# A change to a kernel

A Trainium2 kernel in raw Bass. Each change is traced through the code before it is run; then its result is given, and at the end why.

## The inputs

The reference program's inputs, by name, type and shape:

~~~text
x: float32 [12500, 64]
src: int32 [400000]
dst: int32 [400000]
edge_attr_32: float32 [400000, 32]
L0_gnn_W1: float32 [96, 64]
L0_gnn_b1: float32 [64]
L0_gnn_g1: float32 [64]
L0_gnn_be1: float32 [64]
L0_gnn_W2: float32 [64, 64]
L0_gnn_b2: float32 [64]
L0_gnn_Wu: float32 [128, 64]
L0_gnn_bu: float32 [64]
L0_gnn_gn: float32 [64]
L0_gnn_bn: float32 [64]
L1_gnn_W1: float32 [64, 256]
L1_gnn_b1: float32 [256]
L1_gnn_W2: float32 [256, 64]
L1_gnn_b2: float32 [64]
~~~

## The kernel

This version passes the check below. Parts that the changes do not touch are left out, as marked.

~~~python
import concourse.bass as bass
from concourse import mybir
from contextlib import ExitStack
def build_gnn(nc, x, src, dst, src_rows, dst_rows, dst_heads, head_cols, edge_quads, W1, b1, g1, be1, W2, b2, Wu, bu, gn, bn, M1, c1, M2, c2, out):
    f32, bf16, i32, i16 = mybir.dt.float32, mybir.dt.bfloat16, mybir.dt.int32, mybir.dt.int16
    ALU = mybir.AluOpType
    ACT = mybir.ActivationFunctionType
    X = mybir.AxisListType.X
    EPS = 1e-5
    N, F = x.shape
    ED = W1.shape[0] - F
    BLOCKS, BC = src.shape[1], src.shape[2]
# ... lines 13 to 15 left out
    WIN = 40
    WINDOWS = -(-N // WIN)
    H = M1.shape[1]
    HS = H // 128
    TP = max(t for t in range(1, 129) if N % t == 0)
    T = N // TP
    Q = 4
    CH = 20 if T % 20 == 0 else Q
    CHUNKS = T // CH
    BQ = CH // Q
# ... lines 26 to 30 left out
    NT = -(-N // 128)
    TILES = NT
    DUOS = -(-TILES // 2)
# ... lines 34 to 37 left out
    PARTS = T // UC
    SHARE = 20
    TE = 2 * SHARE
    TL = T - TE
# ... lines 42 to 44 left out
    KC = COLS // 125
    KP = COLS // CHUNKS
    GP = 8
    GPS = 64 // GP
    GW = 128
    assert EB == 8 * 128 and COLS == 125 * KC and (HEAD * KC) % HQ == 0 and COLS % CHUNKS == 0 and TILES == 2 * DUOS
    assert T % UC == 0 and UC % 2 == 0 and FIRST_FREE[-1] < BLOCKS
    assert CHUNKS == BQ and NT <= 98 and 4 * T <= 512 and (BLOCKS - 1) * BC < COLS <= BLOCKS * BC
    assert BC % 4 == 0 and T % CH == 0 and CH % Q == 0 and F == 64 and ED == 32 and TP * Q <= 512
    ctx = ExitStack()
    with ctx:
        def sb(name, shape, dt=f32):
            return ctx.enter_context(nc.sbuf_tensor(name, shape, dt))
        def region(name, size):
            left = [sb(name, [128, size // 4]), 0]
            def view(shape, dt=f32):
                count = 1
                for n in shape[1:]:
                    count *= n
                words = (count * (2 if dt == bf16 else 4) + 3) // 4
                part = left[0][0:shape[0], left[1]:left[1] + words]
                left[1] += words
                assert left[1] <= size // 4, (name, left[1] * 4, size)
                if dt != f32:
                    part = part.bitcast(dt)[:, 0:count]
                if len(shape) > 2:
                    names = "abcd"[:len(shape) - 1]
                    part = part.rearrange(f"p ({' '.join(names)}) -> p {' '.join(names)}",
                                          **{k: n for k, n in zip(names[:-1], shape[1:-1])})
                return part
# ... lines 75 to 77 left out
        def sem(name):
            return ctx.enter_context(nc.semaphore(name))
# ... lines 80 to 82 left out
        xtab = nc.dram_tensor("residual_rows", (N, F), f32, kind="Internal").ap()
        ktab = nc.dram_tensor("source_keys", (E + SLOTS,), f32, kind="Internal").ap()
        etab = nc.dram_tensor("stored_counts_early", (TILES, 2, 128, GW * SHARE), bf16, kind="Internal").ap()
        ltab = nc.dram_tensor("stored_counts_late", (TILES, 128, GW * TL), bf16, kind="Internal").ap()
        cT = sb("cT", [128, N + GW])
# ... lines 88 to 97 left out
        ioh = sb("ioh", [128, 2 * T], bf16)
# ... lines 99 to 109 left out
        m1 = sb("m1", [2 * F, H])
        twin = sb("twin", [128, F])
        c2col = sb("c2col", [128, 1])
        m2 = sb("m2", [128, HS, F])
        gcol = sb("gcol", [128, 2])
        b2col = sb("b2col", [128, 1])
        c1col = sb("c1col", [128, HS])
# ... lines 117 to 119 left out
        ident = sb("ident", [128, 128])
# ... lines 121 to 124 left out
        stat = sb("stat", [TP, 4, CH])
# ... lines 126 to 130 left out
        XB = T * F * 4
        UPD = XB + 5 * CH * F * 4 + 2 * Q * TP * 4
        SETUP = UPD + Q * F * 4
        room = max(SETUP + 4 * (COLS + 1) + 2 * COLS + 2 + 3 * 4 * KP + 1024, XB + 3 * HS * Q * TP * 4,
                   UPD + Q * F * 4 + GW * T * 2, XB + 64384)
        view, again = region("node_buffers", room)
        xs = view([TP, T, F])
        xc = view([TP, CH, F])
        sqc = view([TP, CH, F])
        prow = view([TP, CH, F])
        cols = view([128, 2, Q * TP])
        hpad = view([TP, CH, 2 * F])
        b1q = view([1, Q, F])
# ... lines 144 to 147 left out
        ioh_i = view([128, 2 * T], i32)
        again(XB)
        zn = view([128, UN, BC, F])
        sq = view([128, UN, BC, F])
        msgT = view([128, 2, PAIRS * 128])
        hT = view([128, 2, PAIRS * 128])
        msg = view([128, 2, BC, F])
        STAGES = 3
        stage = view([128, STAGES, 2 * GP * T], bf16)
        PAIR_SLOTS = 4
        low_hot = view([128, PAIR_SLOTS, GP, 128], bf16)
        high_hot = view([128, PAIR_SLOTS, GP, 2 * T], bf16)
        early_counts = [None, view([128, GW * SHARE], bf16)]
        again(XB)
        HB = 3
        hid = view([128, HB, HS, Q * TP])
        feat = view([128, 2, Q * TP])
        again()
# ... lines 166 to 171 stand in the diff
        xu = view([TP, UC, F])
        upd = view([TP, UC, F])
        xuc = view([TP, UC, F])
        xsq = view([TP, UC, F])
        hrow = view([TP, UC, F])
        rest = view([TP, UC, F])
        staged_parts = view([TP, UC, 3, F], bf16)
        buq = view([1, UC // 2, F])
        early_counts[0] = view([128, GW * SHARE], bf16)
        again(XB)
        again(SETUP)
        dst_n1 = view([128, COLS + 1], i32)
        relc = view([128, COLS], bf16)
        part_i = view([128, KP], i32)
# ... lines 186 to 190 left out
        eq23 = [view([128, COLS], bf16) for _ in range(2)]
# ... lines 192 to 194 left out
        view, again = region("edge_buffers", max(3 * F * T * 2, 2 * 4 * BLOCKS * BC + 12 * 1024))
# ... lines 196 to 218 left out
        ps = ctx.enter_context(nc.psum_tensor("ps", [128, 8, 512], f32))
        zp, tp, mp, ag = ([ps[:, 2 * k + i, :] for i in range(2)] for k in range(4))
        x_t = x.rearrange("(t p) f -> p t f", p=TP)
        out_t = out.rearrange("(t p) f -> p t f", p=TP)
        ptab_t = ptab.rearrange("(t p) f -> p t f", p=TP)
        xtab_t = xtab.rearrange("(t p) f -> p t f", p=TP)
# ... lines 225 to 230 left out
        def wait(eng, semaphore, value):
            if not isinstance(value, int) or value > 0:
                eng.wait_ge(semaphore, value)
# ... lines 234 to 245 left out
        def rstd_step(v, k, total, y, t, result=None):
            if k == 0:
                return v.tensor_scalar(total, total, 1.0 / F, EPS, ALU.mult, ALU.add)
            if k == 1:
                return v.tensor_scalar(t.bitcast(i32), total.bitcast(i32), 1, None, ALU.logical_shift_right)
            if k == 2:
                return v.tensor_scalar(y.bitcast(i32), t.bitcast(i32), -1.0, float(0x5F3759DF), ALU.mult, ALU.add)
# ... lines 253 to 256 left out
            return v.scalar_tensor_tensor(y if result is None or k + 1 < RSTD else result, t, 1.5, y, ALU.add, ALU.mult)
# ... lines 258 to 264 left out
        s_x = [sem(f"x_loaded{g}") for g in range(CHUNKS)]
# ... lines 266 to 304 left out
        with nc.Block() as block:
            @block.sync
            def _(sp):
                def load_x(g):
                    sp.dma_start(xs[:, g * CH:(g + 1) * CH, :], x_t[:, g * CH:(g + 1) * CH, :]).then_inc(s_x[g], 16)
# ... lines 310 to 318 left out
                for k in range(2):
                    sp.dma_start(m1[k * F:(k + 1) * F, :], M1).then_inc(s_w, 16)
                sp.dma_start(c2col[0:F, :], c2.unsqueeze(1)).then_inc(s_w, 16)
                sp.dma_start(m2[:, :, :], M2.rearrange("(h p) f -> p h f", p=128)).then_inc(s_w, 16)
                for h in range(HS):
                    sp.dma_start(c1col[:, h:h + 1], c1[h * 128:(h + 1) * 128].unsqueeze(1)).then_inc(s_w, 16)
# ... lines 325 to 334 left out
                for g in range(2, CHUNKS):
# ... lines 336 to 342 left out
                for g in range(CHUNKS):
                    for q in range(BQ):
                        wait(sp, s_prc, BQ * g + q + 1)
                        sp.dma_start(ptab_t[:, g * CH + q * Q:g * CH + (q + 1) * Q, :],
                                     prow[:, q * Q:(q + 1) * Q, :]).then_inc(s_ps[q], 16)
# ... lines 348 to 354 left out
                for q in range(BQ):
                    sp.wait_ge(s_ps[q], 16 * CHUNKS)
                sp.wait_ge(s_pst, 16 * CHUNKS)
                sp.wait_ge(s_pz, 16)
            @block.gpsimd
            def _(pool):
# ... lines 361 to 399 left out
            def _(v):
                v.memset(w2d[:, :], 0.0).then_inc(s_const, 1)
                v.memset(c2col[:, :], 0.0).then_inc(s_const, 1)
# ... lines 403 to 405 left out
                v.memset(cT[:, N:N + GW], 0.0).then_inc(s_const, 1)
# ... lines 407 to 409 left out
                v.tensor_scalar(ident[:, :], iot[:, :], 0.0, None, ALU.is_equal).then_inc(s_const, 1)
# ... lines 411 to 416 left out
                def chunk(g):
                    v.wait_ge(s_x[g], 16)
                    xg = xs[:, g * CH:(g + 1) * CH, :]
                    v.tensor_reduce(stat[:, 0, :], xg, X, ALU.add).then_inc(s_norm, 1)
# ... lines 421 to 426 left out
                    v.tensor_reduce(stat[:, 2, :], sqc[:, :, :], X, ALU.add).then_inc(s_norm, 1)
# ... lines 428 to 431 left out
                def weights():
                    v.wait_ge(s_w, WL)
                    for k, (lo, w) in enumerate(((F, w1n[F:2 * F, :]), (0, b1r[:, :]))
                                              + tuple((i * ED, w1e[i * ED:(i + 1) * ED, i * F:(i + 1) * F]) for i in range(4))):
                        m = wmean[lo:lo + w.shape[0], k:k + 1]
                        v.tensor_reduce(m, w, X, ALU.add).then_inc(s_dstep, 1)
# ... lines 438 to 442 left out
                    v.tensor_copy(b1q[:, :, :], per_tile(b1r[:, :], Q)).then_inc(s_b1, 1)
# ... lines 444 to 469 left out
                def column_keys():
# ... lines 471 to 473 left out
                    for w in range(HEAD):
                        v.tensor_scalar(node[:, w, :], head_k[:, :], float(w), None, ALU.add).then_inc(s_hk, 1)
                    v.wait_ge(s_hk, 1 + HEAD)
                    v.tensor_scalar(node_hi[:, :, :], node[:, :, :], 1.0 / 128, -63.5 / 128, ALU.mult, ALU.add).then_inc(s_hk, 1)
                    v.wait_ge(s_hk, 2 + HEAD)
                    v.tensor_scalar(node_hi[:, :, :], node_hi[:, :, :], float(3 << 22), float(3 << 22),
                                    ALU.add, ALU.subtract).then_inc(s_hk, 1)
                    v.wait_ge(s_hk, 3 + HEAD)
                    v.scalar_tensor_tensor(key_lo[:, :].rearrange("p (w k) -> p w k", w=HEAD), node_hi[:, :, :], -128.0,
                                           node[:, :, :], ALU.mult, ALU.add).then_inc(s_hk, 1)
# ... lines 484 to 527 left out
                for k, least in ((1, HEAD), (3, WIN), (4, SLOTS // 2 + 1)):
                    v.tensor_scalar(worst[:, k:k + 1], worst[:, k:k + 1], 1.0 - least, None, ALU.add).then_inc(s_test, 1)
# ... lines 530 to 540 left out
            def _(a):
                def square(g):
                    wait(a, s_cen, 2 * g + 1)
                    a.activation(sqc[:, :, :], xc[:, :, :], ACT.Square).then_inc(s_sqd, 1)
                def relu(g):
                    wait(a, s_cen, 2 * g + 2)
                    wait(a, s_tr, BQ * g)
                    a.activation(hpad[:, :, F:2 * F], xc[:, :, :], ACT.Relu).then_inc(s_pad, 1)
                def columns(g, q):
                    wait(a, s_tr, BQ * g + q + 1)
                    wait(a, s_cT, BQ * g + max(q - 1, 0))
                    wait(a, s_pr, BQ * g + max(q - 1, 0))
                    a.activation(cols[:, q % 2, :], tp[q % 2][:, 0:Q * TP], ACT.Copy).then_inc(s_cp, 1)
                def table_rows(g, q):
                    wait(a, s_pr, BQ * g + q + 1)
                    wait(a, s_ps[q], 16 * g)
                    a.activation(prow[:, q * Q:(q + 1) * Q, :],
                                 mp[q % 2][0:TP, 0:Q * F].rearrange("p (t f) -> p t f", t=Q),
                                 ACT.Copy).then_inc(s_prc, 1)
                def step(g):
                    last = g - 1
                    for q in range(BQ):
                        if q == min(2, BQ - 1) and g < CHUNKS:
                            square(g)
                        if g > 0:
                            columns(last, q)
                            if q:
                                table_rows(last, q - 1)
                    if g > 0:
                        table_rows(last, BQ - 1)
                    if g < CHUNKS:
                        relu(g)
                a.wait_ge(s_const, 15)
                for g in range(CHUNKS + 1):
                    step(g)
            @block.tensor
            def _(pe):
# ... lines 578 to 580 left out
                def turn(g, q):
                    wait(pe, s_cp, BQ * g + max(q - 1, 0))
                    for t in range(Q):
                        mm = pe.transpose(tp[q % 2][:, t * TP:(t + 1) * TP], hpad[:, q * Q + t, :],
                                          ident[0:TP, 0:TP])
                    mm.then_inc(s_tr, 1)
                def column_counts(w):
                    pe.wait_ge(s_eq, w + 1)
                    for k in range(KC):
                        mm = pe.matmul(zp[1][0:125, w * KC + k:w * KC + k + 1], eqs[w % 4][:, k * 125:(k + 1) * 125],
                                       one_col[:, :], start=True, stop=True)
                    mm.then_inc(s_cnt, 1)
                def column_products(i):
                    last = HEAD * KC // HQ - 1
                    pe.wait_ge(s_hoh, 3 * i + 3)
                    for q in range(HQ):
                        mm = pe.matmul(zp[0][:, 0:NT], hol[:, i % 2, q // 2, :, q % 2], hoh[:, i % 2, q // 2, :, q % 2],
                                       start=(i == 0 and q == 0), stop=(i == last and q == HQ - 1))
                    mm.then_inc(s_hist, 1)
# ... lines 600 to 604 left out
                def chunk(g):
                    wait(pe, s_pad, g + 1)
                    turn(g, 0)
                    for q in range(BQ):
# ... lines 609 to 614 left out
                        for t in range(Q):
                            mm = pe.matmul(mp[q % 2][0:TP, t * F:(t + 1) * F], cols[F:2 * F, q % 2, t * TP:(t + 1) * TP],
                                           w1n[F:2 * F, :], start=False, stop=(t == Q - 1))
                        mm.then_inc(s_pr, 1)
# ... lines 619 to 633 left out
                pe.transpose(ag[0][0:1, 0:128], worst[:, 6:7], ident[:, :]).then_inc(s_wt, 1)
        def gather_column(pool, table, half, j, c, done):
            pool.indirect_dma_start(
                out=gat[:, j, c, :], out_offset=None, in_=table[:, :],
                in_offset=bass.IndirectOffsetOnAxis(ap=idx[:, half, j, c:c + 1], axis=0)).then_inc(done, 16)
# ... lines 639 to 641 left out
        def edge_products(pe, j, o=None):
            o = zp[0] if o is None else o
            for k in range(QUADS):
                mm = pe.matmul(o[:, k * 4 * F:(k + 1) * 4 * F], ea[:, j, k, :], w1e[:, :], start=True, stop=True)
            return mm
        def transposes(pe, j, o=None):
            o = tp[0] if o is None else o
            for k in range(PAIRS):
                mm = pe.transpose(o[:, k * 128:(k + 1) * 128],
# ... lines 651 to 654 left out
        def back_transposes(pe, half):
            for k in range(PAIRS):
                mm = pe.transpose(mp[1][:, k * 128:(k + 1) * 128], msgT[:, half, k * 128:(k + 1) * 128], ident[:, :])
# ... lines 658 to 662 left out
        def window_sums(pe, j, rows_of, to):
            for k in range(PAIRS):
                mm = pe.matmul(to[:, 0:2 * WIN], rows_of[:, 2 * k:2 * k + 2, :].rearrange("p c f -> p (c f)"),
# ... lines 666 to 705 left out
        def flagged(eng):
            return eng.value_load(flag[0:1, 0:1], min_val=0, max_val=1)
# ... lines 708 to 828 left out
        def update_tensor(pe, k, i):
            if i in (0, 2):
                half = i // 2
# ... lines 832 to 837 left out
                for t in range(HALF_U):
                    at = (k * UC + half * HALF_U + t) * TP
                    mm = pe.matmul(upd_bank[0:TP, t * F:(t + 1) * F], cT[:, at:at + TP], wu[:, :],
                                   start=False, stop=(t == HALF_U - 1))
                mm.then_inc(u_u, 1)
            elif i in (22, 24):
                half = (i - 22) // 2
# ... lines 845 to 847 left out
                for m, q in enumerate(PAIRS_U[half]):
                    two = hrow[:, 2 * q:2 * q + 2, :].rearrange("p o f -> p (o f)")
                    mm = pe.transpose(upd_bank[:, m * TP:(m + 1) * TP], two, ident[0:TP, 0:TP])
                mm.then_inc(u_t, 1)
        def update_scalar(a, k, i):
            if i in (0, 2):
                half = i // 2
# ... lines 855 to 873 left out
            elif i in (22, 24):
                half = (i - 22) // 2
# ... lines 876 to 882 left out
        def update_vector(v, k, i):
# ... lines 884 to 906 left out
            elif i == 13:
                wait(v, u_ld, 16 * k + 16)
                wait(v, u_x, 3 * k + 2)
                v.tensor_tensor(xu[:, :, :], xu[:, :, :], xuc[:, :, :], ALU.add).then_inc(u_x, 1)
            elif at == 4:
# ... lines 912 to 915 left out
                v.tensor_reduce(stat[:, 0, 0:UC], of[:, :, :], X, ALU.add).then_inc(u_v, 1)
# ... lines 917 to 922 left out
            elif at == 7:
                wait(v, u_q, 2 * k + (i > 14) + 1)
                v.tensor_reduce(stat[:, 2, 0:UC], xsq[:, :, :], X, ALU.add).then_inc(u_v, 1)
# ... lines 926 to 934 left out
        with nc.Block() as block:
            @block.sync
            def _(sp):
                def step(e, j):
                    s, n = lagged(e, j, 0)
                    if there(n):
                        wait(sp, g_ep, n - UN + 1)
                        load_edges(sp, n, s, g_ea[s])
                    for u in units_at(e, j, STORE):
                        d, at = u // GPS, u % GPS * 2 * GP
                        wait(sp, c_copy, 4 * u + 4)
                        sp.dma_start(etab[d, :, :, at * SHARE:(at + 2 * GP) * SHARE].rearrange("s p k -> p s k"),
                                     stage[:, u % STAGES, 0:2 * GP * TE].rearrange("p (s k) -> p s k", s=2)).then_inc(c_st[u % STAGES], 16)
                        sp.dma_start(ltab[d, :, at * TL:(at + 2 * GP) * TL],
                                     stage[:, u % STAGES, 2 * GP * TE:2 * GP * T]).then_inc(c_st[u % STAGES], 16)
                    i = visit_at(e, j - 1)
                    if i is not None:
                        for k in range(STAGES):
                            wait(sp, c_st[k], 32 * sum(u % STAGES == k for u in range((i // 2 + 1) * GPS)))
                        wait(sp, v_use, i - 1)
                        sp.dma_start(early_counts[i % 2], etab[i // 2, i % 2, :, :]).then_inc(v_load[i % 2], 16)
                    k, i = update_at(e, j - 6)
                    if i < UPDATE_PIECES:
                        update_sync(sp, k, i)
                with sp.If(flagged(sp) == 0):
                    rounds(step, STORE + 3)
                    for k in range(STAGES):
                        sp.wait_ge(c_st[k], 32 * sum(u % STAGES == k for u in range(UNITS)))
            @block.gpsimd
            def _(pool):
                def step(e, j):
                    s, n = lagged(e, j, 0)
                    b = tile_at(e, j, FETCH)
                    if b is not None and b % 2 == 0:
                        d = b // 2
                        wait(pool, c_pair, 1)
                        wait(pool, c_kt, 2 * (d - 1))
                        wait_alone(pool, "gpsimd")
                        pool.indirect_dma_start(
                            out=node_keys[:, d % 2, :, :].rearrange("p k e -> p (k e)").bitcast(f32), out_offset=None,
                            in_=ktab.unsqueeze(1),
                            in_offset=bass.IndirectOffsetOnAxis(ap=pair_off[:, d:d + 1], axis=0)).then_inc(c_gat[d % 2], 16)
                    if there(n):
                        if s == 0:
                            wait(pool, g_idx[j // UN], 16 * (e + 1))
                        wait(pool, g_z, n - AHEAD + 1)
                        wait_alone(pool, "gpsimd")
                        gather(pool, ptab, j // UN, s, g_gat[s])
                with pool.If(flagged(pool) == 0):
                    rounds(step, 0)
            @block.tensor
            def _(pe):
# ... lines 987 to 992 left out
                def pairs(u, part):
# ... lines 994 to 997 left out
                    for i in range(4):
                        k = part * 4 + i
                        mm = pe.matmul(tp[i // 2][:, i % 2 * 2 * T:(i % 2 + 1) * 2 * T], low_hot[:, u % PAIR_SLOTS, k, :],
                                       high_hot[:, u % PAIR_SLOTS, k, :], start=True, stop=True)
                    mm.then_inc(c_use, 1)
                def select_pairs():
                    for k, (of, parity) in enumerate(((off, 0), (deg, 0), (deg, 1))):
                        for h in range(2):
                            mm = pe.matmul(tp[0][h * 64:(h + 1) * 64, k * DUOS:(k + 1) * DUOS], ident[:, parity:128:2],
                                           of[:, h:h + 2 * DUOS - 1:2], start=True, stop=True)
                    mm.then_inc(c_sel, 1)
                def visit(i):
# ... lines 1010 to 1015 left out
                    for t in range(SHARE):
                        mm = pe.matmul(early_bank, early_counts[i % 2][0:TP, t:t + (GW - 1) * SHARE + 1:SHARE],
                                       hparts_early[:, i % 2 * SHARE + t, :, :].rearrange("p k f -> p (k f)"),
                                       start=(t == 0), stop=(t == SHARE - 1))
                    mm.then_inc(v_use, 1)
                def turn_visit(i):
                    wait(pe, v_sum, 2 * i + 2)
                    wait(pe, v_add, i)
                    pe.transpose(early_turned, early_sums[:, i % 2, :], ident[:, :]).then_inc(v_turn, 1)
                def turn_keys(b):
# ... lines 1026 to 1028 left out
                    half = slice(b % 2 * 64, b % 2 * 64 + 64)
                    for k in range(2):
                        mm = pe.matmul(tp[k][:, 4 * T:4 * T + 64], node_keys[:, b // 2 % 2, :, k], identb[:, half], start=True, stop=True)
                    mm.then_inc(c_kt, 1)
# ... lines 1033 to 1090 left out
            def _(a):
                def squares(e, j):
                    half, q = whole_round(e, j, 1)
                    if in_rounds(q):
                        wait(a, g_z, min(q * UN + UN, BLOCKS) if isinstance(q, int) else q * UN + UN)
                        wait(a, g_red, q)
                        a.activation(sq[:, :, :, :].rearrange("p j c f -> p (j c f)"),
                                     zb[:, half, :, :, :].rearrange("p j c f -> p (j c f)"), ACT.Square).then_inc(g_sq, 1)
                        if in_rounds(q + 2):
                            indices_of_round(a, q + 2, half).then_inc(g_idx[half], 16)
                def staged(u, part):
# ... lines 1102 to 1107 left out
                    a.activation(to[:, part], of[:, :, :, 2 * TE:2 * T], ACT.Copy).then_inc(c_copy, 1)
                def copy_keys(b):
                    wait(a, c_kt, b + 1)
                    wait(a, c_hot, (b - 1) * GPS)
                    a.activation(low_key[:, b % 2, :], tp[0][:, 4 * T:4 * T + 64], ACT.Copy).then_inc(c_kc, 1)
                    a.activation(high_key[:, b % 2, :], tp[1][:, 4 * T:4 * T + 64], ACT.Copy).then_inc(c_kc, 1)
                def step(e, j):
# ... lines 1115 to 1117 left out
                    if there(n):
                        wait(a, g_t, n + 1)
                        wait(a, g_m, n + 1 - 2)
                        a.activation(hT[:, s % 2, :], zp[1][:, 0:PAIRS * 128], ACT.Silu,
                                     bias=gcol[:, 1:2], scale=gcol[:, 0:1]).then_inc(g_h, 1)
# ... lines 1123 to 1151 left out
            def _(v):
                def squares_summed(e, j):
                    _, q = whole_round(e, j, 1)
                    if in_rounds(q):
                        wait(v, g_sq, q + 1)
                        wait(v, g_n, q * UN)
                        v.tensor_reduce(st[:, 0, :], sq[:, :, :, :].rearrange("p j c f -> p (j c) f"), X,
                                        ALU.add).then_inc(g_red, 1)
                def chain(e, j, k):
                    _, q = whole_round(e, j, 1)
# ... lines 1162 to 1164 left out
                def z_ready(e, j):
                    s, n = lagged(e, j, 0)
                    if there(n):
# ... lines 1168 to 1170 left out
                        v.tensor_tensor(zb[:, j // UN % 2, s, :, :],
                                        zp[0][:, 0:BC * F].rearrange("p (c f) -> p c f", c=BC),
                                        gat[:, s, :, :], ALU.add).then_inc(g_z, 1)
                def sums_added(e, j):
                    s, n = lagged(e, j, WADD)
                    if there(n):
# ... lines 1177 to 1181 left out
                        if i is not None:
# ... lines 1183 to 1187 left out
                            v.tensor_tensor(sums, sums, early_bank[:, F:2 * F], ALU.add).then_inc(v_one, 1)
                        if turned is not None:
# ... lines 1190 to 1193 left out
                            nodes = cT[0:F, d * GW:(d + 1) * GW]
                            v.tensor_tensor(nodes, nodes, early_turned, ALU.add).then_inc(v_add, 1)
                        if i is not None:
                            wait(v, v_one, 2 * i + 2)
                            v.tensor_tensor(sums, sums, early_bank[:, 2 * F:3 * F], ALU.add).then_inc(v_sum, 2)
# ... lines 1199 to 1214 left out
                def mask(d):
# ... lines 1216 to 1222 left out
                    v.tensor_tensor(high, high, slot_second[:, :], ALU.add).then_inc(c_test, 1)
# ... lines 1224 to 1269 left out
                with v.If(flagged(v) == 0):
# ... lines 1271 to 1274 left out
                    v.tensor_tensor(pair_deg[:, 1, :], pair_deg[:, 0, :], pair_deg[:, 1, :], ALU.add).then_inc(c_msk, 1)
# ... lines 1276 to 1279 left out
        def general(layer, table):
# ... lines 1281 to 1286 left out
            def gsem(name):
                return as_in_first_layer[name] if layer == 0 else sem(f"general{layer}_{name}")
# ... lines 1289 to 1306 left out
            def scalar(a):
                with a.Fori(0, BLOCKS) as n:
                    a.wait_ge(x_done, n + 1)
                    indices(a, n, 0, 0).then_inc(x_idx, 16)
                    if layer == 0:
# ... lines 1312 to 1314 left out
                        a.activation(hT[:, 0, :], tp[0][:, 0:PAIRS * 128], ACT.Silu,
                                     bias=gcol[:, 1:2], scale=gcol[:, 0:1]).then_inc(x_h, 1)
# ... lines 1317 to 1341 left out
            def vector(v):
# ... lines 1343 to 1345 left out
                with v.Fori(0, BLOCKS) as n:
                    v.wait_ge(x_dst, 16 * n + 16)
                    v.memset(wbase[:, :], 0.0).then_inc(x_rel, 1)
                    if layer == 0:
# ... lines 1350 to 1352 left out
                        v.tensor_tensor(z, zp[0][:, 0:BC * F].rearrange("p (c f) -> p c f", c=BC), z,
                                        ALU.add).then_inc(x_z, 1)
                        v.wait_ge(x_sq, n + 1)
                        v.tensor_reduce(st[:, 0, 0:BC], sq[:, 0, :, :], X, ALU.add).then_inc(x_st, 1)
# ... lines 1357 to 1359 left out
                    with v.Fori(0, WINDOWS) as w:
# ... lines 1361 to 1366 left out
                        v.tensor_scalar(wbase[:, :], wbase[:, :], float(WIN), None, ALU.add).then_inc(x_rel, 1)
                        v.wait_ge(x_sum, k + 2)
                        v.wait_ge(x_add, k + 1)
                        to = cT[0:F, bass.ds(w * WIN, WIN)]
# ... lines 1371 to 1376 left out
            with nc.Block() as block:
                @block.sync
                def _(sp):
                    with sp.If(flagged(sp) != 0):
                        sync(sp)
                @block.gpsimd
                def _(pool):
                    with pool.If(flagged(pool) != 0):
                        gpsimd(pool)
                @block.tensor
                def _(pe):
                    with pe.If(flagged(pe) != 0):
                        tensor(pe)
                @block.scalar
                def _(a):
                    with a.If(flagged(a) != 0):
                        scalar(a)
                @block.vector
                def _(v):
                    with v.If(flagged(v) != 0):
                        vector(v)
        general(0, ptab)
        d_load = [sem(f"counts_loaded{s}") for s in range(3)]
        kept = GW * TE
        def load_counts(sp, d):
# ... lines 1402 to 1404 left out
            sp.dma_start(cnt[d % 3][:, kept:GW * T], ltab[d, :, :]).then_inc(d_load[d % 3], 16)
# ... lines 1406 to 1408 left out
        with nc.Block() as block:
            @block.tensor
            def _(pe):
                with pe.If(flagged(pe) != 0):
                    for k in range(PARTS - 1):
                        for i in range(UPDATE_PIECES):
                            update_tensor(pe, k, i)
                for i in range(UPDATE_PIECES):
                    update_tensor(pe, PARTS - 1, i)
            @block.scalar
            def _(a):
                with a.If(flagged(a) != 0):
                    for k in range(PARTS - 1):
                        for i in range(UPDATE_PIECES):
                            update_scalar(a, k, i)
                for i in range(UPDATE_PIECES):
                    update_scalar(a, PARTS - 1, i)
            @block.vector
            def _(v):
                with v.If(flagged(v) != 0):
                    for k in range(PARTS - 1):
                        for i in range(UPDATE_PIECES):
                            update_vector(v, k, i)
                for i in range(UPDATE_PIECES):
                    update_vector(v, PARTS - 1, i)
            @block.sync
            def _(sp):
                with sp.If(flagged(sp) != 0):
                    for k in range(PARTS - 1):
                        for i in range(UPDATE_PIECES):
                            update_sync(sp, k, i)
                update_sync(sp, PARTS - 1, 0)
                sp.wait_ge(u_pst, 16 * (PARTS - 1 - KEPT))
                back = hparts_late[:, 0:TL - UC, :, :].rearrange("p (g t) k f -> p g (t k f)", t=UC)
                sp.dma_start(back, hptab.rearrange("g p r -> p g r")).then_inc(u_back, 16)
                with sp.If(flagged(sp) == 0):
                    for d in range(2):
                        load_counts(sp, d)
                for i in range(1, UPDATE_PIECES):
                    update_sync(sp, PARTS - 1, i)
                sp.wait_ge(u_st, 16 * PARTS)
                sp.wait_ge(u_xst, 16 * PARTS)
                sp.wait_ge(u_back, 16)
                with sp.If(flagged(sp) == 0):
                    for d in range(2):
                        sp.wait_ge(d_load[d], loads_of_slot(d))
        d_sum = sem("tile_summed")
        d_raw = sem("tile_sum_steps")
        d_turn = sem("tile_sums_turned")
        d_add = sem("tile_sums_added")
        wide = [ps[:, k, 0:3 * F] for k in (4, 7)]
# ... lines 1460 to 1472 stand in the diff
                    first = TE if d < VISITED else 0
                    if lo == 0:
                        wait(pe, d_load[d % 3], loads_of_slot(d))
                        wait(pe, d_raw, 3 * (d - 1))
                    for t in range(max(lo, first), hi):
                        if t < TE:
                            of, at, n = cnt[d % 3][0:TP, t // SHARE * GW * SHARE:(t // SHARE + 1) * GW * SHARE], t % SHARE, SHARE
                            h = hparts_early[:, t, :, :]
                        else:
                            of, at, n = cnt[d % 3][0:TP, kept:GW * T], t - TE, TL
                            h = hparts_late[:, t - TE, :, :]
                        mm = pe.matmul(wide[d % 2], of[:, at:at + (GW - 1) * n + 1:n], h.rearrange("p k f -> p (k f)"),
                                       start=(t == first), stop=(t == T - 1))
                    if hi == T:
                        mm.then_inc(d_sum, 1)
                def turn(d):
# ... lines 1489 to 1501 stand in the diff
                    wait(v, d_sum, d + 1)
                    wait(v, d_turn, d - 1)
                    v.tensor_copy(raw[:, d % 2, :], wide[d % 2][:, 0:F]).then_inc(d_raw, 1)
                    for k in range(1, 3):
                        wait(v, d_raw, 3 * d + k)
                        v.tensor_tensor(raw[:, d % 2, :], raw[:, d % 2, :], wide[d % 2][:, k * F:(k + 1) * F], ALU.add).then_inc(d_raw, 1)
                def add_tile(d):
                    wait(v, d_turn, d + 1)
# ... lines 1510 to 1539 stand in the diff
                def hidden(b):
                    wait(pe, e_up, b + 1)
                    wait(pe, e_r, HS * (b - 1))
                    for h in range(HS):
                        half = slice(h * F, (h + 1) * F)
                        pe.matmul(hp[b % 2][h], m1[half, h * 128:(h + 1) * 128], cT[half, nodes(b)],
                                  start=True, stop=True).then_inc(e_h, 1)
                def by_feature(b):
                    wait(pe, e_r, HS * b + HS)
                    wait(pe, e_f, b - 1)
                    for h in range(HS):
                        mm = pe.matmul(byf[b % 2][h * F:(h + 1) * F, :], m2[:, h, :], hid[:, b % HB, h, :], start=True, stop=True)
                    mm.then_inc(e_p, 1)
                def by_node(b):
                    wait(pe, e_f, b + 1)
                    wait(pe, e_x, b - 1)
                    for t in range(Q):
# ... lines 1557 to 1571 stand in the diff
                    wait(a, e_p, b + 1 - HB)
                    for h in range(HS):
                        wait(a, e_h, HS * b + h + 1)
                        a.activation(hid[:, b % HB, h, :], hp[b % 2][h], ACT.Relu, bias=c1col[:, h:h + 1]).then_inc(e_r, 1)
                def features(b):
# ... lines 1577 to 1587 stand in the diff
                    v.tensor_copy(cT[F:2 * F, nodes(b)], cT[0:F, nodes(b)]).then_inc(e_up, 1)
                def result(b):
                    xb = xs[:, b * Q:(b + 1) * Q, :]
# ... lines 1591 to 1611 stand in the diff
def kernel(x, src, dst, edge_attr_32, **weights):
    import numpy as np
    import concourse.bacc as bacc
    from concourse.bass_utils import run_bass_kernel_spmd
    E, ED = edge_attr_32.shape
    edges = 128 * BLOCK_COLUMNS
    blocks = -(-E // edges)
    spare = blocks * edges - E
    arrays = {"x": np.ascontiguousarray(x)}
    src, dst = np.asarray(src), np.asarray(dst)
    nowhere = np.full(spare, 1 << 20, dst.dtype)
    for name, a in (("src", np.append(src, np.zeros(spare, src.dtype))), ("dst", np.append(dst, nowhere))):
        arrays[name] = np.ascontiguousarray(a.reshape(blocks, BLOCK_COLUMNS, 128).transpose(2, 0, 1))
    arrays["src_rows"] = np.ascontiguousarray(src.reshape(128, E // 128))
    following = np.append(dst[E // 128::E // 128], dst.dtype.type(len(x)))
    arrays["dst_rows"] = np.concatenate([dst.reshape(128, E // 128), following[:, None]], axis=1)
    arrays["dst_heads"] = np.ascontiguousarray(np.append(dst, nowhere)[::128].reshape(blocks, BLOCK_COLUMNS))
    arrays["head_cols"] = np.ascontiguousarray(dst[::128].reshape(E // 128 // 125, 125).T)
# ... lines 1630 to 1641 left out
~~~

## The check

Each version is built for the chip and then run in the instruction-level simulator with its race detector on. The run must end, and the outputs must be finite and agree with the reference within bounds. A version can fail by a data race, a semaphore race, a deadlock, NaN or inf, wrong values, a read of memory that it has not written, or a refusal by the build. The simulator fills memory that was never written with NaN and refuses most reads of bytes that still belong to an earlier tile. The race detector takes semaphore waits and drains, with what follows from them, as order. Queue order serves between TensorE's matmuls and transposes, except in the row-tile case below; on another engine it does not order a compute instruction's write after an earlier compute instruction's read, whatever the distance. It also counts as data races, when nothing orders them, two engines on one PSUM bank and 32-partition quadrant, reads included; two matmuls from different row tiles of one tiling mode into one bank and quadrant; and two Pool instructions in which different Q7 cores both read or both write the same 16 partitions, the cores being counted from each operand's start partition. A wait on an engine's compute instruction covers its earlier compute instructions. Most reads of SBUF or PSUM bytes last written under another tensor's name are refused, padding included.

## Change 1, to the kernel above

~~~diff
--- before.py
+++ after.py
@@ -166,6 +166,9 @@
         cnt = [None, None, view([128, GW * T], bf16)]
         cnt[1] = view([128, GW * T], bf16)
         raw = view([128, 2, F])
+        hid_one = view([128, HS, Q * TP])
+        feat_one = view([128, Q * TP])
+        res = view([TP, 2, Q, F])
         again(room - GW * T * 2)
         cnt[0] = view([128, GW * T], bf16)
         again()
@@ -1460,13 +1463,49 @@
         turned = ps[0:F, 5, 0:GW]
         agl = ps[:, 6, :]
         LEAD = TE + TL // 4
+        e_up = sem("mlp_columns_copied_up")
+        e_two = sem("mlp_two_identities_ready")
+        e_h = sem("mlp_hidden_products")
+        e_r = sem("mlp_hidden_ready")
+        e_p = sem("mlp_products_by_feature")
+        e_f = sem("mlp_features_ready")
+        e_o = sem("mlp_products_turned")
+        e_ld = [sem(f"residual_loaded{g}") for g in range(CHUNKS)]
+        e_x = sem("result_ready")
+        e_st = [sem(f"result_stored{k}") for k in range(2)]
+        BATCHES = T // Q
+        last_tile = [((b + 1) * Q * TP - 1) // GW for b in range(BATCHES)]
+        hp_one = [ps[:, h, 0:Q * TP] for h in range(HS)]
+        byf_one = ps[:, 2, 0:Q * TP]
+        op_one = ps[0:TP, 3, 0:Q * F]
+        def nodes(b):
+            return slice(b * (Q * TP), (b + 1) * (Q * TP))
+        def batch_at(d, later):
+            return last_tile.index(d - later) if d - later in last_tile else None
         with nc.Block() as block:
             @block.sync
             def _(sp):
+                def load_batch(b):
+                    wait(sp, e_st[b % 2], 16 * (b // 2))
+                    sp.dma_start(res[:, b % 2, :, :], xtab_t[:, b * Q:(b + 1) * Q, :]).then_inc(e_ld[b % 2], 16)
+                def store_batch(b):
+                    wait(sp, e_x, b + 1)
+                    sp.dma_start(out_t[:, b * Q:(b + 1) * Q, :], res[:, b % 2, :, :]).then_inc(e_st[b % 2], 16)
                 with sp.If(flagged(sp) == 0):
                     for d in range(2, TILES):
                         wait(sp, d_sum, d - 2)
                         load_counts(sp, d)
+                        b = batch_at(d, 9)
+                        if b is not None:
+                            store_batch(b)
+                        b = batch_at(d, 0)
+                        if b is not None:
+                            load_batch(b)
+                    for b in range(BATCHES):
+                        if last_tile[b] + 9 >= TILES:
+                            store_batch(b)
+                    for k in range(2):
+                        sp.wait_ge(e_st[k], 16 * len(range(k, BATCHES, 2)))
             @block.tensor
             def _(pe):
                 def product(d, lo, hi):
@@ -1489,13 +1528,50 @@
                     wait(pe, d_raw, 3 * d + 3)
                     wait(pe, d_add, d)
                     pe.transpose(turned, raw[:, d % 2, :], ident[:, :]).then_inc(d_turn, 1)
+                def hidden(b):
+                    wait(pe, e_up, b + 1)
+                    wait(pe, e_r, HS * b)
+                    for h in range(HS):
+                        half = slice(h * F, (h + 1) * F)
+                        pe.matmul(hp_one[h], m1[half, h * 128:(h + 1) * 128], cT[half, nodes(b)],
+                                  start=True, stop=True).then_inc(e_h, 1)
+                def by_feature(b):
+                    wait(pe, e_r, HS * b + HS)
+                    wait(pe, e_f, b)
+                    for h in range(HS):
+                        mm = pe.matmul(byf_one[h * F:(h + 1) * F, :], m2[:, h, :], hid_one[:, h, :], start=True, stop=True)
+                    mm.then_inc(e_p, 1)
+                def by_node(b):
+                    wait(pe, e_f, b + 1)
+                    wait(pe, e_x, b)
+                    for t in range(Q):
+                        mm = pe.matmul(op_one[:, t * F:(t + 1) * F], feat_one[:, t * TP:(t + 1) * TP], twin[:, :],
+                                       start=True, stop=True)
+                    mm.then_inc(e_o, 1)
                 with pe.If(flagged(pe) == 0):
-                    for d in range(TILES):
-                        product(d, 0, LEAD)
-                        if d > 0:
+                    pe.wait_ge(e_two, 1)
+                    for d in range(TILES + 5):
+                        if d < TILES:
+                            product(d, 0, LEAD)
+                        if 0 < d <= TILES:
                             turn(d - 1)
-                        product(d, LEAD, T)
-                    turn(TILES - 1)
+                        if d < TILES:
+                            product(d, LEAD, T)
+                        for later, stage_of in ((4, by_node), (3, by_feature), (2, hidden)):
+                            b = batch_at(d, later)
+                            if b is not None:
+                                stage_of(b)
+            @block.scalar
+            def _(a):
+                with a.If(flagged(a) == 0):
+                    for b in range(BATCHES):
+                        wait(a, e_p, b)
+                        for h in range(HS):
+                            wait(a, e_h, HS * b + h + 1)
+                            a.activation(hid_one[:, h, :], hp_one[h], ACT.Relu, bias=c1col[:, h:h + 1]).then_inc(e_r, 1)
+                        wait(a, e_p, b + 1)
+                        wait(a, e_o, b)
+                        a.activation(feat_one[:, :], byf_one, ACT.Identity, bias=c2col[:, :]).then_inc(e_f, 1)
             @block.vector
             def _(v):
                 def sum_parts(d):
@@ -1510,30 +1586,32 @@
                     wait(v, d_add, d)
                     to = cT[0:F, d * GW:(d + 1) * GW]
                     v.tensor_tensor(to, to, turned, ALU.add).then_inc(d_add, 1)
+                def up(b):
+                    wait(v, d_add, last_tile[b] + 1)
+                    v.tensor_copy(cT[F:2 * F, nodes(b)], cT[0:F, nodes(b)]).then_inc(e_up, 1)
+                def result(b):
+                    wait(v, e_ld[b % 2], 16 * (b // 2 + 1))
+                    wait(v, e_o, b + 1)
+                    v.tensor_tensor(res[:, b % 2, :, :], res[:, b % 2, :, :], op_one.rearrange("p (t f) -> p t f", t=Q),
+                                    ALU.add).then_inc(e_x, 1)
                 with v.If(flagged(v) == 0):
-                    for d in range(TILES):
-                        if d > 0:
+                    v.tensor_tensor(twin[:, :], ident[:, 0:F], ident[:, F:2 * F], ALU.add).then_inc(e_two, 1)
+                    for d in range(TILES + 6):
+                        if 0 < d <= TILES:
                             add_tile(d - 1)
-                        sum_parts(d)
-                    add_tile(TILES - 1)
+                            b = batch_at(d, 1)
+                            if b is not None:
+                                up(b)
+                        if d < TILES:
+                            sum_parts(d)
+                        b = batch_at(d, 5)
+                        if b is not None:
+                            result(b)
         general(1, htab)
-        e_up = sem("mlp_columns_copied_up")
-        e_two = sem("mlp_two_identities_ready")
-        e_h = sem("mlp_hidden_products")
-        e_r = sem("mlp_hidden_ready")
-        e_p = sem("mlp_products_by_feature")
-        e_f = sem("mlp_features_ready")
-        e_o = sem("mlp_products_turned")
-        e_ld = [sem(f"residual_loaded{g}") for g in range(CHUNKS)]
-        e_x = sem("result_ready")
-        e_st = sem("result_stored")
         hp = [[ps[:, HS * k + h, 0:Q * TP] for h in range(HS)] for k in range(2)]
         byf = [ps[:, 4 + k, 0:Q * TP] for k in range(2)]
         op = [ps[0:TP, 6 + k, 0:Q * F] for k in range(2)]
-        BATCHES = T // Q
         assert HS == 2
-        def nodes(b):
-            return slice(b * (Q * TP), (b + 1) * (Q * TP))
         with nc.Block() as block:
             @block.tensor
             def _(pe):
@@ -1557,15 +1635,16 @@
                         mm = pe.matmul(op[b % 2][:, t * F:(t + 1) * F], feat[:, b % 2, t * TP:(t + 1) * TP], twin[:, :],
                                        start=True, stop=True)
                     mm.then_inc(e_o, 1)
-                pe.wait_ge(e_two, 1)
-                hidden(0)
-                for b in range(BATCHES):
-                    if b + 1 < BATCHES:
-                        hidden(b + 1)
-                    by_feature(b)
-                    if b > 0:
-                        by_node(b - 1)
-                by_node(BATCHES - 1)
+                with pe.If(flagged(pe) != 0):
+                    pe.wait_ge(e_two, 1)
+                    hidden(0)
+                    for b in range(BATCHES):
+                        if b + 1 < BATCHES:
+                            hidden(b + 1)
+                        by_feature(b)
+                        if b > 0:
+                            by_node(b - 1)
+                    by_node(BATCHES - 1)
             @block.scalar
             def _(a):
                 def relu(b):
@@ -1577,11 +1656,12 @@
                     wait(a, e_p, b + 1)
                     wait(a, e_o, b - 1)
                     a.activation(feat[:, b % 2, :], byf[b % 2], ACT.Identity, bias=c2col[:, :]).then_inc(e_f, 1)
-                relu(0)
-                for b in range(BATCHES):
-                    if b + 1 < BATCHES:
-                        relu(b + 1)
-                    features(b)
+                with a.If(flagged(a) != 0):
+                    relu(0)
+                    for b in range(BATCHES):
+                        if b + 1 < BATCHES:
+                            relu(b + 1)
+                        features(b)
             @block.vector
             def _(v):
                 def up(b):
@@ -1591,21 +1671,23 @@
                     wait(v, e_ld[b * Q // CH], 16)
                     wait(v, e_o, b + 1)
                     v.tensor_tensor(xb, xb, op[b % 2].rearrange("p (t f) -> p t f", t=Q), ALU.add).then_inc(e_x, 1)
-                up(0)
-                v.tensor_tensor(twin[:, :], ident[:, 0:F], ident[:, F:2 * F], ALU.add).then_inc(e_two, 1)
-                up(1)
-                for b in range(BATCHES):
-                    if b + 2 < BATCHES:
-                        up(b + 2)
-                    result(b)
+                with v.If(flagged(v) != 0):
+                    up(0)
+                    v.tensor_tensor(twin[:, :], ident[:, 0:F], ident[:, F:2 * F], ALU.add).then_inc(e_two, 1)
+                    up(1)
+                    for b in range(BATCHES):
+                        if b + 2 < BATCHES:
+                            up(b + 2)
+                        result(b)
             @block.sync
             def _(sp):
-                for g in range(CHUNKS):
-                    sp.dma_start(xs[:, g * CH:(g + 1) * CH, :], xtab_t[:, g * CH:(g + 1) * CH, :]).then_inc(e_ld[g], 16)
-                for b in range(BATCHES):
-                    wait(sp, e_x, b + 1)
-                    sp.dma_start(out_t[:, b * Q:(b + 1) * Q, :], xs[:, b * Q:(b + 1) * Q, :]).then_inc(e_st, 16)
-                sp.wait_ge(e_st, 16 * BATCHES)
+                with sp.If(flagged(sp) != 0):
+                    for g in range(CHUNKS):
+                        sp.dma_start(xs[:, g * CH:(g + 1) * CH, :], xtab_t[:, g * CH:(g + 1) * CH, :]).then_inc(e_ld[g], 16)
+                    for b in range(BATCHES):
+                        wait(sp, e_x, b + 1)
+                        sp.dma_start(out_t[:, b * Q:(b + 1) * Q, :], xs[:, b * Q:(b + 1) * Q, :]).then_inc(e_st[0], 16)
+                    sp.wait_ge(e_st[0], 16 * BATCHES)
 BLOCK_COLUMNS = 8
 INPUTS = ["x", "src", "dst", "src_rows", "dst_rows", "dst_heads", "head_cols", "edge_quads", "L0_gnn_W1", "L0_gnn_b1", "L0_gnn_g1", "L0_gnn_be1", "L0_gnn_W2", "L0_gnn_b2",
           "L0_gnn_Wu", "L0_gnn_bu", "L0_gnn_gn", "L0_gnn_bn", "L1_gnn_W1", "L1_gnn_b1", "L1_gnn_W2", "L1_gnn_b2"]
~~~

### Trace

1. The diff, hunk by hunk.
- Node region: `hid_one`, `feat_one` and `res` follow `raw`, before `cnt[0]` at `room - GW * T * 2`.
- Tile-sum block: the `e_*` semaphores, `BATCHES` and `nodes` move up, `e_st` becomes two, and `last_tile`, `hp_one` (banks 0, 1), `byf_one` (bank 2), `op_one` (bank 3) and `batch_at` are new.
- Sync: `load_batch` and `store_batch` are interleaved with `load_counts`, and two final waits are added.
- Tensor: `hidden`, `by_feature` and `by_node` run at lags 2, 3 and 4.
- Scalar: a new program of relus and features.
- Vector: `twin`, `up` at lag 1 and `result` at lag 5.
- Last block: all four engines now sit under `flagged != 0`, storing through `e_st[0]`.

2. Sizes. The printed asserts (TILES even, NT <= 98, 4T <= 512, CHUNKS == BQ) fit N = 12500, which is used as the worked case: TP = 125, T = 100, CH = 20, CHUNKS = BQ = 5, Q*TP = 500, TILES = 98, BATCHES = 25, HS = 2. The result in step 7 is also checked without this choice of N.

3. Does the new storage overlap `cnt[0]`? From offset 0: `cnt[2]` 25600, `cnt[1]` 25600, `raw` 512, `hid_one` 4000, `feat_one` 2000, `res` 2048. The end is 59760. `room` is at least `XB + 64384` = 89984, so `cnt[0]` starts at 64384 or above. No overlap. `cnt[0]` and `cnt[1]` may be loaded in the update block, and neither touches the new buffers.

4. PSUM banks. `wide` uses 4 and 7, `turned` 5, the new stages 0 to 3. Can an engine meet another in one bank?
- `hidden(b)` waits `e_r >= 2b`, so both relus of batch b-1 have read banks 0 and 1.
- `by_feature(b)` waits `e_f >= b`, so the bank 2 read is finished.
- `by_node(b)` waits `e_x >= b`, so the vector read of bank 3 is finished.
- The two `hidden` matmuls use row halves 0-63 and 64-127 but write different banks. The two `by_feature` matmuls contract all 128 rows and write different partition halves of bank 2, so they are not different row tiles.

5. SBUF order for the MLP stages. ACT rewrites `hid_one` only after `wait(a, e_p, b)`, which covers the matmuls of `by_feature(b-1)`. It rewrites `feat_one` after `wait(a, e_o, b)`, which covers `by_node(b-1)`. `by_feature(b)` waits `e_r >= 2b + 2`; `by_node(b)` waits `e_f >= b + 1`. `twin` is written before `e_two`, which PE waits for first. These close.

6. `cT`. `last_tile[0]` = 499 // 128 = 3, and `last_tile[1]` = 999 // 128 = 7. `up(0)` waits `d_add >= 4`, so tiles 0 to 3, columns 0-511, are finished; it copies 0-499. The next vector write, `add_tile(4)`, starts at column 512, beyond both the vector read and PE's later read in `hidden(0)`. Batch 1 reads 500-999 and `add_tile(8)` begins at 1024. A tile after `last_tile[b]` always begins past batch b. Closed. PE's `hidden(0)` at d = 5 waits `e_up >= 1`, given by the vector at d = 4, whose `add_tile(3)` needs only `turn(3)` at PE d = 4. No cycle there.

7. Sync, traced by hand. `last_tile` is 3, 7, 11, 15, 19, ... The loop body at each d is `load_counts`, then `store_batch(batch_at(d, 9))`, then `load_batch(batch_at(d, 0))`.
- d = 3: `batch_at(3, 9)` is None. `load_batch(0)` waits `16 * (0 // 2)` = 0, hence nothing, and raises `e_ld[0]` to 16.
- d = 7: `load_batch(1)` waits for nothing either, and fills slot 1.
- d = 11: `batch_at(11, 9)` looks for 2, which is absent, so no store. `batch_at(11, 0)` is 2, so `load_batch(2)` executes `wait(sp, e_st[b % 2], 16 * (b // 2))`, that is `e_st[0] >= 16`.
- d = 12: `batch_at(12, 9)` looks for 3 and gives 0, so `store_batch(0)` would be issued here.
Is there another source of `e_st[0]`? In this block only `store_batch` increments it, on this same sync program. The `e_st[0]` increment of the last block belongs to the opposite flag branch and is behind this block anyway. So sync waits at d = 11 for a DMA that it would issue at d = 12. The wait can never be met.

8. Does another N avoid it? A store lags its last tile by 9, while the load of batch b+2 comes when d equals `last_tile[b + 2]`. Batches 0 and 2 end 2*Q*TP columns apart, and the assert `TP * Q <= 512` limits that to 1024 columns, exactly 8 tiles. So `last_tile[2] <= last_tile[0] + 8`, always before the lag of 9. With 25 batches the load of batch 2 is always reached inside the loop.

9. What the other engines do. Sync has already issued `load_counts(sp, 11)`. PE's `product(12, 0, LEAD)` waits `d_load[0]` for tile 12's loads, which never come. Vector stops behind `d_sum`, ACT behind `e_h`. `result(0)` at vector d = 8 needs `e_ld[0] >= 16` and `e_o >= 1`; PE gives `e_o` at d = 7, so batch 0's result is finished but is not stored. Nothing outside can free sync.

10. The flag. The cycle lies under `flagged(sp) == 0`, the ordinary path, whose gathered counts feed this block. The test that sets the flag is largely left out, so which inputs take the other path cannot be read; on the flag-set path the last block keeps its earlier order and one semaphore total, `16 * BATCHES`.

11. Remaining places. `load_batch(b)` and `load_batch(b+2)` share a semaphore, but the second would wait for the store, itself behind `e_x`, so increments do not mix. `res` is 125 x 256 elements per slot, matching `xtab_t`'s four rows of tiles. VectorE takes one PSUM input in `result`, as the Trainium skill's PSUM page requires. The semaphore total rises by one; the full total is not printed.

12. Weighing. No race or illegal operand was found before tile 11, and the step 7 self-wait is certain on any schedule once the unflagged path is taken. The leftover doubt is the flag choice and unprinted lines. The forecast is a deadlock, with sync stuck at `load_batch(2)`.

Verdict before the run: it deadlocks (chance of passing: 3 in 100).

### Result

The version deadlocked.

~~~text
DeadlockException: Deadlock detected!
simulate(): machine quiescent with 7 timeline(s) still parked — deadlock:
  Core 0: SP waits for an instruction of its own.
  The program has branches, so an instruction said to be still to come may never run.
  Core 0: SP is stuck at I-72387 (DMACopy, kernel.py:1490): result_stored0 (Sem234) is 0 and must be >= 16. SP I-72391 (DMACopy, kernel.py:1493) would add 16, but comes 2 instructions after this wait, on the same engine; 37 more instructions would add to it.
  Core 0: ACT is stuck at I-81096 (Activation, kernel.py:1571): mlp_hidden_products (Sem223) is 4 and must be >= 5. PE I-73643 (Matmult, kernel.py:1536) would add 1, but comes 127 instructions after I-73512, where PE is stuck; 95 more instructions would add to it.
  Core 0: PL is stuck at I-82413 (EventSemaphore, just before kernel.py:710): barrier_Pool_Activation_PE_DVE_SP_gather (Sem96) is 0 and must be >= 4. ACT I-82404 (Drain, just before kernel.py:710) would add 1, but comes 115 instructions after I-81096, where ACT is stuck; 11 more instructions would add to it.
  Core 0: DVE is stuck at I-81415 (EventSemaphore, just before kernel.py:1588): tile_sums_turned (Sem219) is 11 and must be >= 12. PE I-73530 (Matmult, kernel.py:1530) would add 1, but comes 17 instructions after I-73512, where PE is stuck; 86 more instructions would add to it.
  ... the rest is left out
~~~

## Trying a fix

Step 7 found the fault. SP's stuck DMACopy at line 1490 is `load_batch(2)` at d = 11, where `result_stored0` is 0 and must reach 16. The DMACopy at line 1493, two instructions later, is `store_batch(0)` at d = 12. The repair must issue each store before the load reusing its slot.

~~~diff
--- before.py
+++ after.py
@@ -1496,5 +1496,5 @@
                         wait(sp, d_sum, d - 2)
                         load_counts(sp, d)
-                        b = batch_at(d, 9)
+                        b = batch_at(d, 7)
                         if b is not None:
                             store_batch(b)
@@ -1503,5 +1503,5 @@
                             load_batch(b)
                     for b in range(BATCHES):
-                        if last_tile[b] + 9 >= TILES:
+                        if last_tile[b] + 7 >= TILES:
                             store_batch(b)
                     for k in range(2):
~~~

Alternate batches end 1000 columns apart, so their last tiles differ by 7 or 8. Lag 7 therefore puts the store first, even in the same iteration. The result needs tiles through `last_tile[b] + 5`, whose loads are already issued, so no new cycle appears. The tail test moves too, so every batch is stored once. Remaining doubt is a race or wrong value beyond tile 11 that the deadlock hid, or an unprinted line. Chance of passing: 88 in 100.

The patched version passed the check.

The run confirms that moving the store lag from 9 to 7 lets the block end with correct values; the patched version was not run on a chip. The patch cures the fault and keeps the overlap of the change. It gives up two trips of slack before sync waits on `e_x`. Lag 7 suits the worked sizes, where alternate batches end at least 7 tiles apart; no printed assert secures that gap. No other printed place needs mending.

## Why change 1 failed

The deciding rule is in the code: an engine cannot meet its own wait with a later instruction, so where one engine issues both the loads and the stores of a ring of slots, and each load waits for the store that frees its slot, that store must stand before the load in the engine's program.

Before the change no residual slot was recycled in the last block. Sync loaded each chunk of `xs` once, on its own `e_ld[g]` and with no wait in front.

A chip would hang too (not run): the Trainium skill's DMA page puts semaphore waits on the issuing sequencer before dispatch, and its page on hangs lists unsatisfiable waits as a cause.

The trace in hindsight. Step 7 decided it, and step 8 freed it from the assumed N, apart from the batch count. One statement in step 9 is false: it puts the vector engine behind `d_sum`, while the message has DVE stuck in `add_tile(11)` on `tile_sums_turned` >= 12, the `d_turn` wait, because PE is held in `product(12, 0, LEAD)` before `turn(11)`. The forecast does not rest on it. The message also fits the worked case of step 2. Thirty-seven further adders are 12 remaining even-batch stores plus 25 in the last block. Eleven turns done, one pending and 86 more make 98 tiles. Four hidden products, one pending and 95 more make 100, twice 50. Step 10's doubt about the flag is settled, since the run entered the unflagged branch. Step 11 left the full semaphore total open, and the build accepted the program. The patched version passed, so the check found no race or wrong value behind the deadlock, as steps 3 to 6 had argued for the new buffers, banks and `cT`.

To carry over. When one engine's program both refills and drains a ring of two slots at different lags, compare the trip that refills a slot for batch b+2 with the trip that drains batch b, including the tail after the main loop. The drain must be issued first, because the refill's wait blocks it.
